# A change to a kernel

A Trainium2 kernel in raw Bass. Each change is traced through the code before it is run; then its result is given, and at the end why.

## The inputs

From the reference program:

~~~python
kernel_name = 'mk_adj_resnorm_d2_adj_r2_b9aadf'
_drawn_inputs = setup_inputs
def setup_inputs(seed: int=0):
    np.random.seed(seed)
    _w = jnp.asarray
    def _rec_inputs():
        import jax
        import jax.numpy as jnp
        _gk = jax.random.key(seed)
        x = 7.22e-05 + 1 * jax.random.normal(jax.random.fold_in(_gk, 1), (16, 512, 256), jnp.float32)
        _a = jax.random.bernoulli(jax.random.fold_in(_gk, 2), 0.00390625, (16, 512, 512))
        _a = jnp.logical_or(_a, jnp.swapaxes(_a, -1, -2))
        _a = jnp.logical_or(_a, jnp.eye(512, dtype=bool))
        _af = _a.astype(jnp.float32)
        _af = _af * jax.random.uniform(jax.random.fold_in(_gk, 3), (16, 512, 512), jnp.float32, 0.05, 1)
        adj = _af
        return (x, adj)
    x, adj = _rec_inputs()
    def _L0_gnn_setup():
        import jax, jax.numpy as jnp
        import numpy as np
        key = jax.random.key(seed)
        k1, k2, k3 = jax.random.split(key, 3)
        B, N, F, D = (8, 1024, 256, 256)
        x = jax.random.normal(k1, (B, N, F), dtype=jnp.float32)
        a = jax.random.uniform(k2, (B, N, N), dtype=jnp.float32)
        kernel = jax.random.normal(k3, (F, D), dtype=jnp.float32) * (1.0 / np.sqrt(F))
        return {'x': x, 'a': a, 'kernel': kernel}
    _L0_gnn_all = _L0_gnn_setup()
    _L0_gnn_in = {k: v for k, v in _L0_gnn_all.items() if k in ('kernel',)}
    del _L0_gnn_all
    def _L1_gnn_setup():
        import jax, jax.numpy as jnp
        import numpy as np
        B, N, D = (8, 1024, 256)
        key = jax.random.key(seed)
        ks = jax.random.split(key, 8)
        scale = 0.5 / np.sqrt(D)
        x = jax.random.normal(ks[0], (B, N, D), dtype=jnp.float32)
        adj = jax.random.uniform(ks[1], (B, N, N), dtype=jnp.float32)
        Wq_w = jax.random.normal(ks[2], (D, D), dtype=jnp.float32) * scale
        Wk_w = jax.random.normal(ks[3], (D, D), dtype=jnp.float32) * scale
        Wv_w = jax.random.normal(ks[4], (D, D), dtype=jnp.float32) * scale
        Wq_b = jnp.zeros((D,), dtype=jnp.float32)
        Wk_b = jnp.zeros((D,), dtype=jnp.float32)
        Wv_b = jnp.zeros((D,), dtype=jnp.float32)
        return {'x': x, 'adj': adj, 'Wq_w': Wq_w, 'Wq_b': Wq_b, 'Wk_w': Wk_w, 'Wk_b': Wk_b, 'Wv_w': Wv_w, 'Wv_b': Wv_b}
    _L1_gnn_all = _L1_gnn_setup()
    _L1_gnn_in = {k: v for k, v in _L1_gnn_all.items() if k in ('Wq_w', 'Wq_b', 'Wk_w', 'Wk_b', 'Wv_w', 'Wv_b')}
    del _L1_gnn_all
    return {'x': x, 'adj': adj, 'L0_gnn_kernel': _L0_gnn_in['kernel'], 'L1_gnn_Wq_w': _L1_gnn_in['Wq_w'], 'L1_gnn_Wq_b': _L1_gnn_in['Wq_b'], 'L1_gnn_Wk_w': _L1_gnn_in['Wk_w'], 'L1_gnn_Wk_b': _L1_gnn_in['Wk_b'], 'L1_gnn_Wv_w': _L1_gnn_in['Wv_w'], 'L1_gnn_Wv_b': _L1_gnn_in['Wv_b']}
def setup_inputs(seed=0):
    import zlib
    import numpy as np
    out = dict(_drawn_inputs(seed))
    spreads = {'L1_gnn_Wq_b': (0.0, 0.1), 'L1_gnn_Wk_b': (0.0, 0.1), 'L1_gnn_Wv_b': (0.0, 0.1)}
    factors = {}
    for name, (base, spread) in spreads.items():
        noise = np.random.default_rng([zlib.crc32(name.encode()), seed]).standard_normal(out[name].shape)
        drawn = base * np.exp(spread * noise) if base else spread * noise
        out[name] = jnp.asarray(drawn.astype(out[name].dtype))
    for name, factor in factors.items():
        out[name] = (out[name] * factor).astype(out[name].dtype)
    return out
~~~

## The kernel

This version passes the check below. Parts that the changes do not touch are left out, as marked.

~~~python
import concourse.bass as bass
from concourse import mybir
from contextlib import ExitStack
P = 128
GRAPHS = 16
NODES = 512
FEATURES = 256
BLOCKS = NODES // P
CHUNKS = FEATURES // P
HALF = NODES // 2
VCOLS = FEATURES + 2
BANK = 512
EPS = 1e-5
COPIES = 64
def build(nc, x, adj_t, w0, wq_bq, wk, wv_t, bq_rep, bk_rep, bv_rep, identity, out):
    f32, f32r = mybir.dt.float32, mybir.dt.float32r
    ALU, ACT, AX = mybir.AluOpType, mybir.ActivationFunctionType, mybir.AxisListType
    with ExitStack() as ctx:
        def sbuf(name, shape, dtype=f32):
            return ctx.enter_context(nc.sbuf_tensor(name, shape, dtype))
        def sem(name):
            return ctx.enter_context(nc.semaphore(name))
        adj = sbuf("adj", [P, 2, BLOCKS, NODES])
        xin = sbuf("xin", [P, 2, BLOCKS, FEATURES])
        adj_h = sbuf("adj_h", [P, BLOCKS, NODES], f32r)
        adj_l = sbuf("adj_l", [P, BLOCKS, NODES], f32r)
        x_h = sbuf("x_h", [P, BLOCKS, FEATURES], f32r)
        x_l = sbuf("x_l", [P, BLOCKS, FEATURES], f32r)
        warm = sbuf("warm", [P, HALF], f32r)
        t_h = sbuf("t_h", [P, CHUNKS, NODES], f32r)
        t_l = sbuf("t_l", [P, CHUNKS, NODES], f32r)
        r = sbuf("r", [P, BLOCKS, FEATURES])
        x1 = sbuf("x1", [P, BLOCKS, FEATURES])
        x1b = sbuf("x1b", [P, BLOCKS, FEATURES])
        x1t_h = sbuf("x1t_h", [P, CHUNKS, NODES], f32r)
        x1t_l = sbuf("x1t_l", [P, CHUNKS, NODES], f32r)
        y_h = sbuf("y_h", [P, CHUNKS, NODES], f32r)
        y_l = sbuf("y_l", [P, CHUNKS, NODES], f32r)
        v_h = sbuf("v_h", [P, BLOCKS, VCOLS], f32r)
        v_l = sbuf("v_l", [P, BLOCKS, VCOLS], f32r)
        c_key = sbuf("c_key", [P, BLOCKS])
        expo = sbuf("expo", [P, BLOCKS, NODES])
        wgt = sbuf("wgt", [P, BLOCKS, NODES])
        wgt_h = sbuf("wgt_h", [P, BLOCKS, NODES], f32r)
        wgt_l = sbuf("wgt_l", [P, BLOCKS, NODES], f32r)
        u = sbuf("u", [P, BLOCKS, FEATURES])
        yout = sbuf("yout", [P, 2, BLOCKS, FEATURES])
        x_abs = sbuf("x_abs", [P, BLOCKS, FEATURES])
        x_sum = sbuf("x_sum", [P, BLOCKS])
        neg_half = sbuf("neg_half", [P, BLOCKS])
        stats1 = sbuf("stats1", [P, BLOCKS, 6])
# ... lines 52 to 78 left out
        psum = ctx.enter_context(nc.psum_tensor("psum", [P, 8, BANK], f32))
        Y_BANK = [4, 5]
        V_BANK = [6, 7, 2, 3]
        S_BANK = [4, 5, 0, 1]
        O_BANK = [2, 3]
        Q_BANK = [4, 5, 6, 7]
        X1T_BANK = [2, 3]
        T_BANK = [0, 1]
        FOLD_BANK = [4, 5]
        BIAS_BANK = 6
        WARM_BANK = 7
        x_in = [sem("x_in0"), sem("x_in1")]
        x0_in = [sem(f"x0_in{k}") for k in range(BLOCKS)]
        adj_in = [[sem(f"adj_in{k}_{p}") for p in range(2)] for k in range(BLOCKS)]
        stored = [sem("stored0"), sem("stored1")]
        last_stored = [sem(f"last_stored{n}") for n in range(3)]
        w0_in, wk_in, wq_in, wv_in, bv_in, id_in = (
            sem(n) for n in ("w0_in", "wk_in", "wq_in", "wv_in", "bv_in", "id_in"))
        bk_in, bqr_in = sem("bk_in"), sem("bqr_in")
        warm_set, const_set, w0h_out, w0l_out = sem("warm_set"), sem("const_set"), sem("w0h_out"), sem("w0l_out")
        fold_mm, bias_mm, bias_out = sem("fold_mm"), sem("bias_mm"), sem("bias_out")
        wqkh_out, wqkl_out = sem("wqkh_out"), sem("wqkl_out")
        wvc_out, wvh_out, wvl_out = sem("wvc_out"), sem("wvh_out"), sem("wvl_out")
        x0h_out, x0l_out = sem("x0h_out"), sem("x0l_out")
        xh_out, xl_out = sem("xh_out"), sem("xl_out")
        adjh_out, adjl_out = sem("adjh_out"), sem("adjl_out")
        t_mm, th_out, tl_out = sem("t_mm"), sem("th_out"), sem("tl_out")
        o_mm, r_out = sem("o_mm"), sem("r_out")
        xsum_out = sem("xsum_out")
        mv1_out, var1_out = sem("mv1_out"), sem("var1_out")
# ... lines 109 to 114 left out
        c_out = sem("c_out")
        s_mm, exp_out = sem("s_mm"), sem("exp_out")
        wgt_out, wgth_out, wgtl_out = sem("wgt_out"), sem("wgth_out"), sem("wgtl_out")
        q_mm, rsum_out, u_out = sem("q_mm"), sem("rsum_out"), sem("u_out")
        mv2_out, var2_out, rstd2_out, shift2_out = sem("mv2_out"), sem("var2_out"), sem("rstd2_out"), sem("shift2_out")
        norm_out, norm_out_dve = sem("norm_out"), sem("norm_out_dve")
        def reach(engine, semaphore, i, m, each, nth):
            value = m * each + nth
            if isinstance(i, int):
                if i * each + value > 0:
                    engine.wait_ge(semaphore, i * each + value)
            else:
                engine.wait_ge(semaphore, i * each + value)
        def reach_dma(engine, by_parity, i, m, earlier=0):
            value = 16 * (m // 2 + 1 - earlier)
            if isinstance(i, int):
                if 8 * i + value > 0:
                    engine.wait_ge(by_parity[m % 2], 8 * i + value)
            else:
                engine.wait_ge(by_parity[m % 2], i * 8 + value)
        def exists(i, m):
            return not isinstance(i, int) or 0 <= i + m < GRAPHS
        def is_first(i, m):
            return isinstance(i, int) and i + m == 0
        def is_last(i, m):
            return isinstance(i, int) and i + m == GRAPHS - 1
        def each_turn(engine, turn):
            for b in range(-2, 2):
                turn(0, b)
            with engine.Fori(1, GRAPHS // 2 - 2) as pair:
                for m in range(2):
                    turn(pair * 2, m)
            for b in range(GRAPHS - 4, GRAPHS + 1):
                turn(0, b)
        def graph(dram, i, m):
            return dram[bass.ds(i + m, 1), :, :].rearrange("g p n -> (g p) n")
        def passes(high, low, moving_high, moving_low):
            return ((high, moving_high), (high, moving_low), (low, moving_high))
        def low_last(high, low, moving_high, moving_low):
            return ([(high, mv, c) for c in range(CHUNKS) for mv in (moving_high, moving_low)]
                    + [(low, moving_high, c) for c in range(CHUNKS)])
        block = ctx.enter_context(nc.Block())
        @block.sync
        def _(sp):
            def load_x(i, m):
                sp.dma_start(xin[:, m % 2].rearrange("p k f -> p (k f)"), graph(x, i, m)).then_inc(x_in[m % 2], 16)
            def store_last(part, blocks):
                cols = slice(blocks[0] * FEATURES, (blocks[-1] + 1) * FEATURES)
                sp.dma_start(out[GRAPHS - 1, :, cols],
                             yout[:, (GRAPHS - 1) % 2, blocks[0]:blocks[-1] + 1, :].rearrange("p k f -> p (k f)")
                             ).then_inc(last_stored[part], 16)
            def load_adj(i, m, k):
                sp.dma_start(adj[:, m % 2, k, :], graph(adj_t, i, m)[:, k * NODES:(k + 1) * NODES]
                             ).then_inc(adj_in[k][m % 2], 16)
            for k in range(BLOCKS):
                sp.dma_start(xin[:, 0, k, :], x[0, :, k * FEATURES:(k + 1) * FEATURES]).then_inc(x0_in[k], 16)
                load_adj(0, 0, k)
            for tile, dram, loaded in ((w0_f, w0, w0_in), (wk_f, wk, wk_in), (wq_f, wq_bq, wq_in)):
                sp.dma_start(tile[:, :, :].rearrange("p k f -> p (k f)"), dram).then_inc(loaded, 16)
            load_x(0, 1)
            sp.dma_start(bkr[:, :, :].rearrange("p k f -> p (k f)"), bk_rep).then_inc(bk_in, 16)
            sp.dma_start(bqr[:, :, :].rearrange("p k f -> p (k f)"), bq_rep).then_inc(bqr_in, 16)
            for k in range(BLOCKS):
                load_adj(0, 1, k)
            sp.dma_start(ident[:, :], identity).then_inc(id_in, 16)
            sp.dma_start(wv_f[:, :, :].rearrange("p k f -> p (k f)"), wv_t).then_inc(wv_in, 16)
            sp.dma_start(bv[:, :], bv_rep).then_inc(bv_in, 16)
            def turn(i, m):
                if exists(i, m) and exists(i, m + 2):
                    for k in range(BLOCKS):
                        reach(sp, wgt_out, i, m, 4, k + 1)
                        load_adj(i, m + 2, k)
                if exists(i, m - 1):
                    if is_last(i, m - 1):
                        for k in (2, 3):
                            sp.wait_ge(norm_out_dve, k - 1)
                            store_last(k - 1, (k,))
                    else:
                        reach(sp, norm_out, i, m - 1, 2, 2)
                        sp.dma_start(graph(out, i, m - 1), yout[:, (m - 1) % 2].rearrange("p k f -> p (k f)")
                                     ).then_inc(stored[(m - 1) % 2], 16)
                if exists(i, m + 1) and exists(i, m + 3):
                    reach(sp, r_out, i, m + 1, 2, 2)
                    load_x(i, m + 3)
                if is_last(i, m):
                    sp.wait_ge(norm_out, 2 * GRAPHS - 1)
                    store_last(0, (0, 1))
            each_turn(sp, turn)
            sp.wait_ge(stored[0], 16 * GRAPHS // 2)
            sp.wait_ge(stored[1], 16 * (GRAPHS // 2 - 1))
            for part in range(3):
                sp.wait_ge(last_stored[part], 16)
        @block.tensor
        def _(pe):
            def fold_weights():
                pe.wait_ge(wk_in, 16)
                pe.wait_ge(wq_in, 16)
                for c in range(CHUNKS):
                    for o in range(CHUNKS):
                        last = nc.tensor.matmul(psum[:, FOLD_BANK[c], 0:VCOLS], wk_f[:, o, c * P:(c + 1) * P],
                                                wq_f[:, o, :], start=(o == 0), stop=(o == CHUNKS - 1))
                last.then_inc(fold_mm, 1)
            def fold_biases():
                pe.wait_ge(bk_in, 16)
                pe.wait_ge(bqr_in, 16)
                for c in range(CHUNKS):
                    for o in range(CHUNKS):
                        nc.tensor.matmul(psum[:, BIAS_BANK, c * COPIES:(c + 1) * COPIES], wq_f[:, o, c * P:(c + 1) * P],
                                         bkr[:, o, :], start=(o == 0), stop=(o == CHUNKS - 1))
                for o in range(CHUNKS):
                    last = nc.tensor.matmul(psum[:, BIAS_BANK, CHUNKS * COPIES:(CHUNKS + 1) * COPIES], bqr[:, o, :],
                                            bkr[:, o, :], start=(o == 0), stop=(o == CHUNKS - 1))
                last.then_inc(bias_mm, 1)
            def make_y(i, m):
                def add_high(fo, c):
                    for w in (wqk_h, wqk_l):
                        nc.tensor.matmul(psum[:, Y_BANK[fo], :], w[:, c, fo * P:(fo + 1) * P], x1t_h[:, c, :],
                                         start=(c == 0 and w is wqk_h), stop=False)
                def add_low(fo, c):
                    return nc.tensor.matmul(psum[:, Y_BANK[fo], :], wqk_h[:, c, fo * P:(fo + 1) * P], x1t_l[:, c, :],
                                            start=False, stop=(c == CHUNKS - 1))
                reach(pe, u_out, i, m - 1, 4, 2)
# ... lines 237 to 248 left out
            def make_v(i, m):
                reach(pe, u_out, i, m - 1, 4, 4)
                for k in range(BLOCKS):
                    rows = slice(k * P, (k + 1) * P)
                    for n, (st, mv, c) in enumerate(low_last(x1t_h, x1t_l, wv_h, wv_l)):
                        last = nc.tensor.matmul(psum[:, V_BANK[k], 0:VCOLS], st[:, c, rows], mv[:, c, :],
                                                start=(n == 0), stop=(n == 3 * CHUNKS - 1))
                    if k % 2:
                        last.then_inc(v_mm, 1)
            def make_scores(i, m):
                reach(pe, yh_out, i, m, 2, 2)
                reach(pe, yl_out, i, m, 2, 2)
                for k in range(BLOCKS):
                    if k == 2 and exists(i, m + 1):
                        reach(pe, tl_out, i, m + 1, 2, 2)
                    rows = slice(k * P, (k + 1) * P)
                    for n, (st, mv, c) in enumerate(low_last(y_h, y_l, x1t_h, x1t_l)):
                        last = nc.tensor.matmul(psum[:, S_BANK[k], :], st[:, c, rows], mv[:, c, :],
                                                start=(n == 0), stop=(n == 3 * CHUNKS - 1))
                    last.then_inc(s_mm, 1)
            def add_to_t(f, k):
                cols = slice(f * P, (f + 1) * P)
                for n, (st, mv) in enumerate(passes(x_h, x_l, adj_h, adj_l)):
                    last = nc.tensor.matmul(psum[:, T_BANK[f], :], st[:, k, cols], mv[:, k, :],
                                            start=(k == 0 and n == 0), stop=(k == BLOCKS - 1 and n == 2))
                return last
            def make_first_t():
                for k in range(BLOCKS):
                    pe.wait_ge(x0h_out, k + 1)
                    pe.wait_ge(x0l_out, k + 1)
                    pe.wait_ge(adjh_out, k + 1)
                    pe.wait_ge(adjl_out, k + 1)
                    for f in range(CHUNKS):
                        last = add_to_t(f, k)
                        if k == BLOCKS - 1:
                            last.then_inc(t_mm, 1)
            def make_t(i, m, f):
                if f == 0:
                    reach(pe, xh_out, i, m, 1, 0)
                    reach(pe, xl_out, i, m, 1, 0)
                    reach(pe, exp_out, i, m - 2, 4, 4)
                for k in range(BLOCKS):
                    if f == 0:
                        reach(pe, adjh_out, i, m, 4, k + 1)
                        reach(pe, adjl_out, i, m, 4, k + 1)
                    last = add_to_t(f, k)
                last.then_inc(t_mm, 1)
# ... lines 296 to 323 left out
            def make_x1t(i, m, half):
                reach(pe, x1_out, i, m, 2, half + 1)
                for c in range(CHUNKS):
                    for k in (2 * half, 2 * half + 1):
                        if c == 0 and k % 2:
                            reach(pe, x1_out_act, i, m, 2, half + 1)
                        last = nc.tensor.transpose(psum[:, X1T_BANK[c], k * P:(k + 1) * P],
                                                   x1[:, k, c * P:(c + 1) * P], ident[:, :])
                    if half == 1:
                        last.then_inc(x1t_mm, 1)
            def keep_warm(products):
                for _ in range(products):
                    nc.tensor.matmul(psum[:, WARM_BANK, 0:HALF], warm[:, 0:P], warm[:, :], start=True, stop=True)
            pe.wait_ge(warm_set, 1)
            keep_warm(19)
            def turn(i, m):
                if exists(i, m):
                    if is_first(i, m):
                        pe.wait_ge(wqkh_out, 1)
                        pe.wait_ge(wqkl_out, 1)
                        pe.wait_ge(wvc_out, 1)
                        pe.wait_ge(bias_out, 1)
                    make_y(i, m)
                    if is_first(i, m):
                        pe.wait_ge(wvh_out, 1)
                        pe.wait_ge(wvl_out, 1)
                    make_v(i, m)
                    make_scores(i, m)
                if exists(i, m + 1):
                    if is_first(i, m + 1):
                        pe.wait_ge(w0h_out, 1)
                        pe.wait_ge(w0l_out, 1)
                    make_o(i, m + 1)
                    if is_first(i, m + 1):
                        fold_weights()
                        fold_biases()
                if is_last(i, m):
                    make_attention(i, m, range(BLOCKS), (0, 1))
                    make_attention(i, m, (0, 1), (2, 3))
                    make_attention(i, m, (2,), (2, 3))
                    make_attention(i, m, (3,), (2, 3))
                elif exists(i, m):
                    for q in range(3):
                        make_attention(i, m, (q,))
                    if exists(i, m + 2):
                        make_attention(i, m, (3,))
                if is_first(i, m + 2):
                    make_first_t()
                elif exists(i, m + 2):
                    make_t(i, m + 2, 0)
                if exists(i, m + 1):
                    if is_first(i, m + 1):
                        pe.wait_ge(id_in, 16)
                    make_x1t(i, m + 1, 0)
                    if exists(i, m) and not exists(i, m + 2):
                        make_attention(i, m, (3,), (0,))
                    make_x1t(i, m + 1, 1)
                    if exists(i, m) and not exists(i, m + 2):
                        make_attention(i, m, (3,), range(1, BLOCKS))
                if exists(i, m + 2) and not is_first(i, m + 2):
                    make_t(i, m + 2, 1)
            each_turn(pe, turn)
        @block.scalar
        def _(act):
            flat = lambda t: t[:, :, :].rearrange("p a b -> p (a b)")
            nc.scalar.preload_act_table(ACT.Exp)
            def split_x(i, m):
                reach_dma(act, x_in, i, m, earlier=(m + 1) % 2)
                nc.scalar.activation(x_h[:, :, :], xin[:, m % 2], ACT.Copy).then_inc(xh_out, 1)
            def split_adj(i, m, k):
                reach_dma(act, adj_in[k], i, m)
                nc.scalar.activation(adj_h[:, k, :], adj[:, m % 2, k, :], ACT.Copy).then_inc(adjh_out, 1)
            def split_t(i, m, f):
                reach(act, t_mm, i, m, 2, f + 1)
                nc.scalar.activation(t_h[:, f, :], psum[:, T_BANK[f], :], ACT.Copy).then_inc(th_out, 1)
            def sum_x(i, m):
                for k in range(BLOCKS):
                    last = nc.scalar.activation(x_abs[:, k, :], xin[:, m % 2, k, :], ACT.Abs,
                                                accum_out=x_sum[:, k:k + 1])
                last.then_inc(xsum_out, 1)
            for k in range(BLOCKS):
                act.wait_ge(x0_in[k], 16)
                nc.scalar.activation(x_h[:, k], xin[:, 0, k], ACT.Copy).then_inc(x0h_out, 1)
                split_adj(0, 0, k)
            def normalise(i, m, pair):
                reach(act, shift2_out, i, m, 2, pair + 1)
                if pair == 0:
                    reach_dma(act, stored, i, m - 2)
                for k in (2 * pair, 2 * pair + 1):
                    last = nc.scalar.activation(yout[:, m % 2, k, :], u[:, k, :], ACT.Identity,
                                                bias=shift2[:, k:k + 1], scale=rstd2[:, k:k + 1])
                last.then_inc(norm_out, 1)
            def scale_x1(i, m, half):
                k = 2 * half + 1
                reach(act, shift1_out, i, m, 2, half + 1)
                nc.scalar.activation(x1[:, k, :], r[:, k, :], ACT.Identity, bias=shift1[:, k:k + 1],
                                     scale=mrstd1[:, k:k + 1]).then_inc(x1_out_act, 1)
            def turn(i, m):
                now, after, later = exists(i, m), exists(i, m + 1), exists(i, m + 2)
                if after:
                    split_t(i, m + 1, 1)
                if now:
                    for fo in range(CHUNKS):
                        if is_first(i, m) and fo == 0:
                            act.wait_ge(bias_out, 1)
                        reach(act, y_mm, i, m, 2, fo + 1)
                        nc.scalar.activation(y_h[:, fo, :], psum[:, Y_BANK[fo], :], ACT.Identity,
                                             bias=y_bias[:, fo:fo + 1]).then_inc(yh_out, 1)
                if later and not is_first(i, m + 2):
                    split_x(i, m + 2)
                if is_first(i, m + 2):
                    act.wait_ge(w0_in, 16)
                    nc.scalar.activation(flat(w0_h), flat(w0_f), ACT.Copy).then_inc(w0h_out, 1)
                if now:
                    for pair in range(2):
                        reach(act, v_mm, i, m, 2, pair + 1)
                        b = V_BANK[2 * pair]
                        nc.scalar.activation(v_h[:, 2 * pair:2 * pair + 2, 0:FEATURES], psum[:, b:b + 2, 0:FEATURES],
                                             ACT.Copy).then_inc(vh_out, 1)
                def split_weights(k):
                    reach(act, wgt_out, i, m, 4, k + 1)
                    nc.scalar.activation(wgt_h[:, k, :], wgt[:, k, :], ACT.Copy).then_inc(wgth_out, 1)
                if now:
                    reach(act, c_out, i, m, 1, 1)
                    for k in range(BLOCKS):
                        reach(act, s_mm, i, m, 4, k + 1)
                        nc.scalar.activation(expo[:, k, :], psum[:, S_BANK[k], :], ACT.Exp,
                                             bias=c_key[:, k:k + 1]).then_inc(exp_out, 1)
                        if k:
                            split_weights(k - 1)
                    split_weights(BLOCKS - 1)
                if is_first(i, m + 1):
                    act.wait_ge(fold_mm, 1)
                    nc.scalar.activation(wqk_h[:, :, :], psum[:, FOLD_BANK[0]:FOLD_BANK[0] + 2, 0:FEATURES],
                                         ACT.Copy).then_inc(wqkh_out, 1)
                if later and not is_first(i, m + 2):
                    split_adj(i, m + 2, 0)
                    split_adj(i, m + 2, 1)
                if exists(i, m - 1) and not is_last(i, m - 1):
                    normalise(i, m - 1, 0)
                    normalise(i, m - 1, 1)
                if later and not is_first(i, m + 2):
                    split_adj(i, m + 2, 2)
                if after:
                    scale_x1(i, m + 1, 0)
                if later and not is_first(i, m + 2):
                    split_adj(i, m + 2, 3)
                if after:
                    scale_x1(i, m + 1, 1)
                if later:
                    split_t(i, m + 2, 0)
                if after:
                    for c in range(CHUNKS):
                        reach(act, x1t_mm, i, m + 1, 2, c + 1)
                        nc.scalar.activation(x1t_h[:, c, :], psum[:, X1T_BANK[c], :], ACT.Copy).then_inc(x1th_out, 1)
                if later:
                    sum_x(i, m + 2)
                if is_first(i, m + 1):
                    act.wait_ge(wvc_out, 1)
                    nc.scalar.activation(flat(wv_h), flat(wv_f), ACT.Copy).then_inc(wvh_out, 1)
                if is_last(i, m):
                    normalise(i, m, 0)
            each_turn(act, turn)
        @block.vector
        def _(dve):
            as32 = lambda ap: ap.bitcast(f32)
            nc.vector.memset(as32(warm[:, :]), 0.0).then_inc(warm_set, 1)
            nc.vector.memset(neg_half[:, :], -0.5).then_inc(const_set, 1)
            nc.vector.memset(as32(v_h[:, :, FEATURES:FEATURES + 1]), 1.0)
            nc.vector.memset(as32(v_h[:, :, FEATURES + 1:VCOLS]), 0.0)
            nc.vector.memset(as32(v_l[:, :, FEATURES:VCOLS]), 0.0)
            def split_t(i, m, f):
                reach(dve, th_out, i, m, 2, f + 1)
                nc.vector.tensor_tensor(t_l[:, f, :], psum[:, T_BANK[f], :], as32(t_h[:, f, :]),
                                        ALU.subtract).then_inc(tl_out, 1)
            def invert_sums(i, m, queries):
                for q in queries:
                    reach(dve, q_mm, i, m, 4, q + 1)
                    nc.vector.reciprocal(rsum[:, q:q + 1], psum[:, Q_BANK[q], FEATURES:FEATURES + 1]).then_inc(rsum_out, 1)
            def add_attention(i, m, queries):
                if queries[0] == 0:
                    reach(dve, x1b_out, i, m, 1, 1)
                for q in queries:
                    reach(dve, rsum_out, i, m, 4, q + 1)
                    nc.vector.scalar_tensor_tensor(u[:, q, :], psum[:, Q_BANK[q], 0:FEATURES], rsum[:, q:q + 1],
                                                   x1b[:, q, :], ALU.mult, ALU.add).then_inc(u_out, 1)
            def sum_statistics(i, m, queries):
                for q in queries:
                    reach(dve, u_out, i, m, 4, q + 1)
                    nc.vector.bn_stats(stats2[:, q, :], u[:, q, :])
            def find_variances(i, m, pairs):
                dve.drain()
                for pair in pairs:
                    for q in (2 * pair, 2 * pair + 1):
                        last = nc.vector.bn_aggr(mv2[:, q, :], stats2[:, q, :])
                    last.then_inc(mv2_out, 1)
                for pair in pairs:
                    blocks = slice(2 * pair, 2 * pair + 2)
                    reach(dve, mv2_out, i, m, 2, pair + 1)
                    nc.vector.tensor_scalar(var2[:, blocks], mv2[:, blocks, 1], EPS, None, ALU.add).then_inc(var2_out, 1)
            def find_shift(i, m, pair):
                blocks = slice(2 * pair, 2 * pair + 2)
                reach(dve, rstd2_out, i, m, 2, pair + 1)
                nc.vector.scalar_tensor_tensor(shift2[:, blocks], mv2[:, blocks, 0], -1.0, rstd2[:, blocks],
                                               ALU.mult, ALU.mult).then_inc(shift2_out, 1)
            def turn(i, m):
                now, after, later = exists(i, m), exists(i, m + 1), exists(i, m + 2)
                finish = exists(i, m - 1) and not is_last(i, m - 1)
                if exists(i, m - 1) and is_last(i, m - 1):
                    invert_sums(i, m - 1, (2, 3))
                    dve.wait_ge(norm_out, 2 * GRAPHS - 2)
                    add_attention(i, m - 1, (2, 3))
                    find_shift(i, m - 1, 0)
# ... lines 537 to 543 left out
                if is_first(i, m + 2):
                    for k in range(BLOCKS):
                        dve.wait_ge(adjh_out, k + 1)
                        nc.vector.tensor_tensor(adj_l[:, k, :], adj[:, 0, k, :], as32(adj_h[:, k, :]),
                                                ALU.subtract).then_inc(adjl_out, 1)
                if after:
                    split_t(i, m + 1, 1)
                for fo in range(CHUNKS):
                    if finish:
                        sum_statistics(i, m - 1, (2 * fo, 2 * fo + 1))
                    if now:
                        reach(dve, yh_out, i, m, 2, fo + 1)
                        nc.vector.scalar_tensor_tensor(y_l[:, fo, :], psum[:, Y_BANK[fo], :], y_bias[:, fo:fo + 1],
                                                       as32(y_h[:, fo, :]), ALU.add, ALU.subtract).then_inc(yl_out, 1)
                if finish:
                    find_variances(i, m - 1, (0, 1))
                if now:
                    for pair in range(2):
                        reach(dve, vh_out, i, m, 2, pair + 1)
                        b = V_BANK[2 * pair]
                        if pair == 1:
                            for p, col in ((0, V_BANK[0]), (1, V_BANK[2])):
                                last = nc.vector.tensor_scalar(c_key[:, 2 * p:2 * p + 2], psum[:, col:col + 2, FEATURES],
                                                               bqbk[:, 0:1], None, ALU.add)
                            last.then_inc(c_out, 1)
                        nc.vector.tensor_tensor(v_l[:, 2 * pair:2 * pair + 2, 0:FEATURES], psum[:, b:b + 2, 0:FEATURES],
                                                as32(v_h[:, 2 * pair:2 * pair + 2, 0:FEATURES]),
                                                ALU.subtract).then_inc(vl_out, 1)
                if finish:
                    find_shift(i, m - 1, 0)
                    find_shift(i, m - 1, 1)
                def split_weights(k):
                    reach(dve, wgth_out, i, m, 4, k + 1)
                    nc.vector.tensor_tensor(wgt_l[:, k, :], wgt[:, k, :], as32(wgt_h[:, k, :]),
                                            ALU.subtract).then_inc(wgtl_out, 1)
                if now:
                    for k in range(BLOCKS):
                        reach(dve, exp_out, i, m, 4, k + 1)
                        nc.vector.tensor_tensor(wgt[:, k, :], expo[:, k, :], adj[:, m % 2, k, :],
                                                ALU.mult).then_inc(wgt_out, 1)
                        if k:
                            split_weights(k - 1)
                    split_weights(BLOCKS - 1)
                if after:
                    for half in range(2):
                        blocks = slice(2 * half, 2 * half + 2)
                        reach(dve, o_mm, i, m + 1, 2, half + 1)
                        nc.vector.scalar_tensor_tensor(r[:, blocks, :].rearrange("p k f -> p (k f)"),
                                                       psum[:, O_BANK[half], :], 0.0,
                                                       xin[:, (m + 1) % 2, blocks, :].rearrange("p k f -> p (k f)"),
                                                       ALU.max, ALU.add).then_inc(r_out, 1)
                        reach(dve, r_out, i, m + 1, 2, half + 1)
                        for k in (2 * half, 2 * half + 1):
                            nc.vector.bn_stats(stats1[:, k, :], r[:, k, :])
# ... lines 598 to 616 left out
                if is_last(i, m):
                    dve.wait_ge(norm_out, 2 * GRAPHS - 3)
                    invert_sums(i, m, (0, 1))
                    add_attention(i, m, (0, 1))
                elif now:
                    reach(dve, norm_out, i, m - 1, 2, 2)
                    invert_sums(i, m, range(BLOCKS))
                    add_attention(i, m, range(BLOCKS))
                if later:
                    split_t(i, m + 2, 0)
                if is_first(i, m + 1):
                    dve.wait_ge(wqkh_out, 1)
                    nc.vector.tensor_tensor(wqk_l[:, :, :], psum[:, FOLD_BANK[0]:FOLD_BANK[0] + 2, 0:FEATURES],
                                            as32(wqk_h[:, :, :]), ALU.subtract).then_inc(wqkl_out, 1)
                    dve.wait_ge(bias_mm, 1)
                    nc.vector.tensor_copy(bqbk[:, :], psum[:, BIAS_BANK, CHUNKS * COPIES:CHUNKS * COPIES + 1])
                    nc.vector.tensor_copy(y_bias[:, :], psum[:, BIAS_BANK, 0:CHUNKS * COPIES:COPIES]).then_inc(bias_out, 1)
                if after:
                    for c in range(CHUNKS):
                        reach(dve, x1th_out, i, m + 1, 2, c + 1)
                        nc.vector.tensor_tensor(x1t_l[:, c, :], psum[:, X1T_BANK[c], :], as32(x1t_h[:, c, :]),
                                                ALU.subtract).then_inc(x1tl_out, 1)
                if is_first(i, m + 1):
                    dve.wait_ge(wv_in, 16)
                    nc.vector.tensor_copy(wv_f[:, :, FEATURES],
                                          psum[:, FOLD_BANK[0]:FOLD_BANK[0] + 2, FEATURES]).then_inc(wvc_out, 1)
                if is_last(i, m):
                    sum_statistics(i, m, (0, 1))
                    find_variances(i, m, (0,))
            each_turn(dve, turn)
        @block.gpsimd
        def _(pool):
            flat = lambda t: t[:, :, :].rearrange("p a b -> p (a b)")
            as32 = lambda ap: ap.bitcast(f32)
            def split_x(i, m):
                reach(pool, xh_out, i, m, 1, 0)
                nc.gpsimd.tensor_tensor(x_l[:, :, :], xin[:, m % 2], as32(x_h[:, :, :]),
                                        ALU.subtract).then_inc(xl_out, 1)
            def split_adj(i, m, blocks):
                for k in blocks:
                    reach(pool, adjh_out, i, m, 4, k + 1)
                    nc.gpsimd.tensor_tensor(adj_l[:, k, :], adj[:, m % 2, k, :], as32(adj_h[:, k, :]),
                                            ALU.subtract).then_inc(adjl_out, 1)
            def find_deviation(i, m, pair):
                blocks = slice(2 * pair, 2 * pair + 2)
                reach(pool, var2_out, i, m, 2, pair + 1)
                nc.gpsimd.tensor_tensor(rstd2[:, blocks], var2[:, blocks], neg_half[:, blocks],
                                        ALU.pow).then_inc(rstd2_out, 1)
            def find_first_deviation(i, m, half):
                blocks = slice(2 * half, 2 * half + 2)
                reach(pool, var1_out, i, m, 2, half + 1)
                nc.gpsimd.tensor_tensor(rstd1[:, blocks], var1[:, blocks], neg_half[:, blocks],
                                        ALU.pow).then_inc(rstd1_out, 1)
            for k in range(BLOCKS):
                pool.wait_ge(x0h_out, k + 1)
                nc.gpsimd.tensor_tensor(x_l[:, k], xin[:, 0, k], as32(x_h[:, k]), ALU.subtract).then_inc(x0l_out, 1)
            pool.wait_ge(w0h_out, 1)
            nc.gpsimd.tensor_tensor(flat(w0_l), flat(w0_f), as32(flat(w0_h)), ALU.subtract).then_inc(w0l_out, 1)
            pool.wait_ge(const_set, 1)
            def turn(i, m):
                loads = exists(i, m + 2) and not is_first(i, m + 2)
                if exists(i, m):
                    if is_first(i, m):
                        pool.wait_ge(bv_in, 16)
                    reach(pool, x1_out, i, m, 2, 2)
                    reach(pool, x1_out_act, i, m, 2, 2)
                    reach(pool, u_out, i, m - 1, 4, 4)
                    nc.gpsimd.tensor_tensor(x1b[:, :, :], x1[:, :, :],
                                            bv[:, :].unsqueeze(1).to_broadcast([P, BLOCKS, FEATURES]),
                                            ALU.add).then_inc(x1b_out, 1)
                if exists(i, m - 1):
                    if not is_last(i, m - 1):
                        find_deviation(i, m - 1, 0)
                    find_deviation(i, m - 1, 1)
                if loads:
                    split_x(i, m + 2)
                    split_adj(i, m + 2, (0, 1))
                if exists(i, m + 1):
                    find_first_deviation(i, m + 1, 0)
                if loads:
                    split_adj(i, m + 2, (2,))
                if exists(i, m + 1):
                    find_first_deviation(i, m + 1, 1)
                if loads:
                    split_adj(i, m + 2, (3,))
                if is_first(i, m + 1):
                    pool.wait_ge(wvh_out, 1)
                    nc.gpsimd.tensor_tensor(flat(wv_l), flat(wv_f), as32(flat(wv_h)), ALU.subtract).then_inc(wvl_out, 1)
                if is_last(i, m):
                    find_deviation(i, m, 0)
            each_turn(pool, turn)
def kernel(x, adj, L0_gnn_kernel, L1_gnn_Wq_w, L1_gnn_Wq_b, L1_gnn_Wk_w, L1_gnn_Wk_b, L1_gnn_Wv_w, L1_gnn_Wv_b):
    import numpy as np
    import concourse.bacc as bacc
    from concourse import mybir as mb
    from concourse.bass_utils import run_bass_kernel_spmd
    def by_partition(a):
        a = np.asarray(a)
        *lead, rows, n = a.shape
        a = a.reshape(*lead, rows // P, P, n)
        return np.ascontiguousarray(np.moveaxis(a, -3, -2).reshape(*lead, P, rows // P * n))
    wv_t = np.asarray(L1_gnn_Wv_w).T
    wv_t = np.concatenate([wv_t, np.zeros((FEATURES, VCOLS - FEATURES), wv_t.dtype)], axis=1)
    bq = np.asarray(L1_gnn_Wq_b)[:, None]
    wq_bq = np.concatenate([np.asarray(L1_gnn_Wq_w), bq, np.zeros_like(bq)], axis=1)
    ins = {
        "x": by_partition(x),
        "adj_t": by_partition(np.swapaxes(np.asarray(adj), 1, 2)),
        "w0": by_partition(L0_gnn_kernel),
        "wq_bq": by_partition(wq_bq),
# ... lines 727 to 734 left out
    args = [nc.dram_tensor(f"in_{n}", a.shape, mb.dt.from_np(a.dtype), kind="ExternalInput").ap() for n, a in ins.items()]
    out = nc.dram_tensor("out", (GRAPHS, P, BLOCKS * FEATURES), mb.dt.float32, kind="ExternalOutput").ap()
# ... lines 737 to 741 left out
~~~

## The check

Each version is built for the chip and then run in the instruction-level simulator with its race detector on. The run must end, and the outputs must be finite and agree with the reference within bounds. A version can fail by a data race, a semaphore race, a deadlock, NaN or inf, wrong values, a read of memory that it has not written, or a refusal by the build. The simulator fills memory that was never written with NaN and refuses most reads of bytes that still belong to an earlier tile. The race detector takes semaphore waits and drains, with what follows from them, as order. Queue order serves between TensorE's matmuls and transposes, except in the row-tile case below; on another engine it does not order a compute instruction's write after an earlier compute instruction's read, whatever the distance. It also counts as data races, when nothing orders them, two engines on one PSUM bank and 32-partition quadrant, reads included; two matmuls from different row tiles of one tiling mode into one bank and quadrant; and two Pool instructions in which different Q7 cores both read or both write the same 16 partitions, the cores being counted from each operand's start partition. A wait on an engine's compute instruction covers its earlier compute instructions. Most reads of SBUF or PSUM bytes last written under another tensor's name are refused, padding included.

## Change 1, to the kernel above

~~~diff
--- before.py
+++ after.py
@@ -12,6 +12,8 @@
 BANK = 512
 EPS = 1e-5
 COPIES = 64
+RING = 3
+SIX = 6
 def build(nc, x, adj_t, w0, wq_bq, wk, wv_t, bq_rep, bk_rep, bv_rep, identity, out):
     f32, f32r = mybir.dt.float32, mybir.dt.float32r
     ALU, ACT, AX = mybir.AluOpType, mybir.ActivationFunctionType, mybir.AxisListType
@@ -20,7 +22,7 @@
             return ctx.enter_context(nc.sbuf_tensor(name, shape, dtype))
         def sem(name):
             return ctx.enter_context(nc.semaphore(name))
-        adj = sbuf("adj", [P, 2, BLOCKS, NODES])
+        adj = sbuf("adj", [P, RING, BLOCKS, NODES])
         xin = sbuf("xin", [P, 2, BLOCKS, FEATURES])
         adj_h = sbuf("adj_h", [P, BLOCKS, NODES], f32r)
         adj_l = sbuf("adj_l", [P, BLOCKS, NODES], f32r)
@@ -39,7 +41,6 @@
         v_h = sbuf("v_h", [P, BLOCKS, VCOLS], f32r)
         v_l = sbuf("v_l", [P, BLOCKS, VCOLS], f32r)
         c_key = sbuf("c_key", [P, BLOCKS])
-        expo = sbuf("expo", [P, BLOCKS, NODES])
         wgt = sbuf("wgt", [P, BLOCKS, NODES])
         wgt_h = sbuf("wgt_h", [P, BLOCKS, NODES], f32r)
         wgt_l = sbuf("wgt_l", [P, BLOCKS, NODES], f32r)
@@ -89,7 +90,7 @@
         WARM_BANK = 7
         x_in = [sem("x_in0"), sem("x_in1")]
         x0_in = [sem(f"x0_in{k}") for k in range(BLOCKS)]
-        adj_in = [[sem(f"adj_in{k}_{p}") for p in range(2)] for k in range(BLOCKS)]
+        adj_in = [[sem(f"adj_in{k}_{p}") for p in range(RING)] for k in range(BLOCKS)]
         stored = [sem("stored0"), sem("stored1")]
         last_stored = [sem(f"last_stored{n}") for n in range(3)]
         w0_in, wk_in, wq_in, wv_in, bv_in, id_in = (
@@ -121,17 +122,18 @@
         def reach(engine, semaphore, i, m, each, nth):
             value = m * each + nth
             if isinstance(i, int):
-                if i * each + value > 0:
-                    engine.wait_ge(semaphore, i * each + value)
+                if value > 0:
+                    engine.wait_ge(semaphore, value)
             else:
-                engine.wait_ge(semaphore, i * each + value)
-        def reach_dma(engine, by_parity, i, m, earlier=0):
-            value = 16 * (m // 2 + 1 - earlier)
+                engine.wait_ge(semaphore, i * (SIX * each) + value)
+        def reach_dma(engine, by_turn, i, m, earlier=0):
+            depth = len(by_turn)
+            value = 16 * (m // depth + 1 - earlier)
             if isinstance(i, int):
-                if 8 * i + value > 0:
-                    engine.wait_ge(by_parity[m % 2], 8 * i + value)
+                if value > 0:
+                    engine.wait_ge(by_turn[m % depth], value)
             else:
-                engine.wait_ge(by_parity[m % 2], i * 8 + value)
+                engine.wait_ge(by_turn[m % depth], i * (16 * SIX // depth) + value)
         def exists(i, m):
             return not isinstance(i, int) or 0 <= i + m < GRAPHS
         def is_first(i, m):
@@ -141,13 +143,13 @@
         def each_turn(engine, turn):
             for b in range(-2, 2):
                 turn(0, b)
-            with engine.Fori(1, GRAPHS // 2 - 2) as pair:
-                for m in range(2):
-                    turn(pair * 2, m)
-            for b in range(GRAPHS - 4, GRAPHS + 1):
+            with engine.Fori(0, 2) as i:
+                for m in range(2, 2 + SIX):
+                    turn(i, m)
+            for b in range(GRAPHS - 2, GRAPHS + 1):
                 turn(0, b)
         def graph(dram, i, m):
-            return dram[bass.ds(i + m, 1), :, :].rearrange("g p n -> (g p) n")
+            return dram[bass.ds(i * SIX + m, 1), :, :].rearrange("g p n -> (g p) n")
         def passes(high, low, moving_high, moving_low):
             return ((high, moving_high), (high, moving_low), (low, moving_high))
         def low_last(high, low, moving_high, moving_low):
@@ -164,8 +166,8 @@
                              yout[:, (GRAPHS - 1) % 2, blocks[0]:blocks[-1] + 1, :].rearrange("p k f -> p (k f)")
                              ).then_inc(last_stored[part], 16)
             def load_adj(i, m, k):
-                sp.dma_start(adj[:, m % 2, k, :], graph(adj_t, i, m)[:, k * NODES:(k + 1) * NODES]
-                             ).then_inc(adj_in[k][m % 2], 16)
+                sp.dma_start(adj[:, m % RING, k, :], graph(adj_t, i, m)[:, k * NODES:(k + 1) * NODES]
+                             ).then_inc(adj_in[k][m % RING], 16)
             for k in range(BLOCKS):
                 sp.dma_start(xin[:, 0, k, :], x[0, :, k * FEATURES:(k + 1) * FEATURES]).then_inc(x0_in[k], 16)
                 load_adj(0, 0, k)
@@ -182,8 +184,10 @@
             def turn(i, m):
                 if exists(i, m) and exists(i, m + 2):
                     for k in range(BLOCKS):
-                        reach(sp, wgt_out, i, m, 4, k + 1)
+                        reach(sp, wgt_out, i, m - 1, 4, k + 1)
                         load_adj(i, m + 2, k)
+                    reach(sp, r_out, i, m, 2, 2)
+                    load_x(i, m + 2)
                 if exists(i, m - 1):
                     if is_last(i, m - 1):
                         for k in (2, 3):
@@ -193,9 +197,6 @@
                         reach(sp, norm_out, i, m - 1, 2, 2)
                         sp.dma_start(graph(out, i, m - 1), yout[:, (m - 1) % 2].rearrange("p k f -> p (k f)")
                                      ).then_inc(stored[(m - 1) % 2], 16)
-                if exists(i, m + 1) and exists(i, m + 3):
-                    reach(sp, r_out, i, m + 1, 2, 2)
-                    load_x(i, m + 3)
                 if is_last(i, m):
                     sp.wait_ge(norm_out, 2 * GRAPHS - 1)
                     store_last(0, (0, 1))
@@ -392,7 +393,7 @@
                 nc.scalar.activation(x_h[:, :, :], xin[:, m % 2], ACT.Copy).then_inc(xh_out, 1)
             def split_adj(i, m, k):
                 reach_dma(act, adj_in[k], i, m)
-                nc.scalar.activation(adj_h[:, k, :], adj[:, m % 2, k, :], ACT.Copy).then_inc(adjh_out, 1)
+                nc.scalar.activation(adj_h[:, k, :], adj[:, m % RING, k, :], ACT.Copy).then_inc(adjh_out, 1)
             def split_t(i, m, f):
                 reach(act, t_mm, i, m, 2, f + 1)
                 nc.scalar.activation(t_h[:, f, :], psum[:, T_BANK[f], :], ACT.Copy).then_inc(th_out, 1)
@@ -420,8 +421,12 @@
                                      scale=mrstd1[:, k:k + 1]).then_inc(x1_out_act, 1)
             def turn(i, m):
                 now, after, later = exists(i, m), exists(i, m + 1), exists(i, m + 2)
+                loads = later and not is_first(i, m + 2)
                 if after:
                     split_t(i, m + 1, 1)
+                if loads:
+                    split_adj(i, m + 2, 0)
+                    split_adj(i, m + 2, 1)
                 if now:
                     for fo in range(CHUNKS):
                         if is_first(i, m) and fo == 0:
@@ -429,7 +434,8 @@
                         reach(act, y_mm, i, m, 2, fo + 1)
                         nc.scalar.activation(y_h[:, fo, :], psum[:, Y_BANK[fo], :], ACT.Identity,
                                              bias=y_bias[:, fo:fo + 1]).then_inc(yh_out, 1)
-                if later and not is_first(i, m + 2):
+                if loads:
+                    split_adj(i, m + 2, 2)
                     split_x(i, m + 2)
                 if is_first(i, m + 2):
                     act.wait_ge(w0_in, 16)
@@ -447,7 +453,7 @@
                     reach(act, c_out, i, m, 1, 1)
                     for k in range(BLOCKS):
                         reach(act, s_mm, i, m, 4, k + 1)
-                        nc.scalar.activation(expo[:, k, :], psum[:, S_BANK[k], :], ACT.Exp,
+                        nc.scalar.activation(wgt[:, k, :], psum[:, S_BANK[k], :], ACT.Exp,
                                              bias=c_key[:, k:k + 1]).then_inc(exp_out, 1)
                         if k:
                             split_weights(k - 1)
@@ -456,19 +462,13 @@
                     act.wait_ge(fold_mm, 1)
                     nc.scalar.activation(wqk_h[:, :, :], psum[:, FOLD_BANK[0]:FOLD_BANK[0] + 2, 0:FEATURES],
                                          ACT.Copy).then_inc(wqkh_out, 1)
-                if later and not is_first(i, m + 2):
-                    split_adj(i, m + 2, 0)
-                    split_adj(i, m + 2, 1)
+                if loads:
+                    split_adj(i, m + 2, 3)
                 if exists(i, m - 1) and not is_last(i, m - 1):
                     normalise(i, m - 1, 0)
                     normalise(i, m - 1, 1)
-                if later and not is_first(i, m + 2):
-                    split_adj(i, m + 2, 2)
                 if after:
                     scale_x1(i, m + 1, 0)
-                if later and not is_first(i, m + 2):
-                    split_adj(i, m + 2, 3)
-                if after:
                     scale_x1(i, m + 1, 1)
                 if later:
                     split_t(i, m + 2, 0)
@@ -579,7 +579,7 @@
                 if now:
                     for k in range(BLOCKS):
                         reach(dve, exp_out, i, m, 4, k + 1)
-                        nc.vector.tensor_tensor(wgt[:, k, :], expo[:, k, :], adj[:, m % 2, k, :],
+                        nc.vector.tensor_tensor(wgt[:, k, :], wgt[:, k, :], adj[:, m % RING, k, :],
                                                 ALU.mult).then_inc(wgt_out, 1)
                         if k:
                             split_weights(k - 1)
@@ -655,7 +655,7 @@
             def split_adj(i, m, blocks):
                 for k in blocks:
                     reach(pool, adjh_out, i, m, 4, k + 1)
-                    nc.gpsimd.tensor_tensor(adj_l[:, k, :], adj[:, m % 2, k, :], as32(adj_h[:, k, :]),
+                    nc.gpsimd.tensor_tensor(adj_l[:, k, :], adj[:, m % RING, k, :], as32(adj_h[:, k, :]),
                                             ALU.subtract).then_inc(adjl_out, 1)
             def find_deviation(i, m, pair):
                 blocks = slice(2 * pair, 2 * pair + 2)
@@ -684,21 +684,18 @@
                     nc.gpsimd.tensor_tensor(x1b[:, :, :], x1[:, :, :],
                                             bv[:, :].unsqueeze(1).to_broadcast([P, BLOCKS, FEATURES]),
                                             ALU.add).then_inc(x1b_out, 1)
+                if loads:
+                    split_adj(i, m + 2, (0, 1, 2))
                 if exists(i, m - 1):
                     if not is_last(i, m - 1):
                         find_deviation(i, m - 1, 0)
                     find_deviation(i, m - 1, 1)
                 if loads:
                     split_x(i, m + 2)
-                    split_adj(i, m + 2, (0, 1))
+                    split_adj(i, m + 2, (3,))
                 if exists(i, m + 1):
                     find_first_deviation(i, m + 1, 0)
-                if loads:
-                    split_adj(i, m + 2, (2,))
-                if exists(i, m + 1):
                     find_first_deviation(i, m + 1, 1)
-                if loads:
-                    split_adj(i, m + 2, (3,))
                 if is_first(i, m + 1):
                     pool.wait_ge(wvh_out, 1)
                     nc.gpsimd.tensor_tensor(flat(wv_l), flat(wv_f), as32(flat(wv_h)), ALU.subtract).then_inc(wvl_out, 1)
~~~

### Trace

1. Hunks in order.
- `RING = 3`, `SIX = 6` are added.
- `adj` goes from two slots to three; `expo` goes away.
- `adj_in` has three semaphores per block.
- `reach` and `reach_dma` scale the loop variable by six turns; `reach_dma` takes its depth from the list length.
- `each_turn` now unrolls turns -2..1, loops `Fori(0, 2)` over m = 2..7, and unrolls 14..16. `graph` uses `i * SIX + m`.
- SP: `load_adj` indexes by `RING`, waits on `wgt_out` of m-1, and `load_x(i, m + 2)` replaces `load_x(i, m + 3)`.
- ACT: the splits of `adj` move ahead; exp writes `wgt`.
- DVE: `wgt` is multiplied in place.
- Pool: `adj` blocks 0..2 are split before `find_deviation`, block 3 before both `find_first_deviation` calls.

2. Turn coverage. i = 0 gives turns 2..7, i = 1 gives 8..13, then 14, 15, 16; all turns -2..16 occur once. In the loop `exists` is always true; the largest index is turn 13's graph 15, which exists. The slots `m % 2` and `m % RING` stay right because 6 is a multiple of both.

3. Wait arithmetic. `reach` gives i*6*each + m*each + nth, so turn 8 (i = 1, m = 2) with each 4 and nth 1 asks 24 + 8 + 1 = 33 = 8*4 + 1. For `adj_in`, 96 // 3 = 32 per i. Graph 10 is the fourth load of slot 1 (1, 4, 7, 10): i = 1, m = 4 gives 32 + 16*(1+1) = 64 = 4*16. For `x_in`, 48 per i: graph 10 is even, graph 0 came through `x0_in`, so graphs 2, 4, 6, 8, 10 make 80; i = 1, m = 4 gives 48 + 16*(2+1-1) = 80. For `stored`, normalising graph 1 in turn 2 asks `stored[1]` at i*48 + 16*(-1//2+1) = 0, and graph 7 asks 48, the stores of 1, 3 and 5. The old loop's first trip also formed 0 (pair 1: 16 - 16). All agree.

4. Space. `adj` gains 4*512*4 = 8192 bytes per partition and `expo` gives back 8192. Four semaphores more leaves the visible names near a hundred, against the 256 on the core, of which some are reserved.

5. Does `load_adj(i, m + 2, k)` overwrite a block still read? Graph m+2 uses the slot of graph m-1. The wait `reach(sp, wgt_out, i, m - 1, 4, k + 1)` covers the DVE product of m-1. That product waited on `exp_out`, hence on `s_mm` and on the earlier `make_t` of m-1, which waited on `adjh_out` and `adjl_out`; so ACT's and Pool's reads are finished too. Turn 0: value is at most 0, no wait, slot 2 is fresh. Turn 1: graph 3 into slot 0 waits `wgt_out` at 1..4. Turn 13: graph 15 into slot 0 waits 4*12+k+1, graph 12. The previous DMA on the same `adj_in` is inside the same chain, so no two loads share a semaphore in flight.

6. x loads. Graph g still waits for `r_out` of g-2. `r` on DVE comes after DVE's `split_t(g-2, 1)` wait on `th_out`, which on ACT stands after `sum_x` of g-2. Pool's read of `xin` is behind `xl_out`, then PE's `make_t`, then `o_mm`. Loads for 2..15 occur at turns 0..13; 0 and 1 are in the prologue.

7. Does the early `split_adj(i, m + 2, 0)` overwrite `adj_h` while PE reads graph m+1? Just before it ACT runs `split_t(i, m + 1, 1)`, which waits `t_mm` at 2(m+1)+2, the end of `make_t(m+1, 1)`. PE had waited `adjl_out` for all four blocks, so the reads of `adj_h` by Pool (DVE for graph 0) are covered as well. At turn -1 this is `t_mm` 2, both halves of `make_first_t`. The same wait covers `x_h`. Pool's new `adj_l` and `x_l` writes follow `adjh_out`/`xh_out`, so they inherit it. In `adjl_out` the four DVE increments precede any Pool increment through that chain: no mixed count.

8. In-place `wgt`. ACT's exp of graph m+1 block k writes bytes that, for graph m, ACT read for `wgt_h` and DVE read for `wgt_l`. ACT's queue order does not count for write after read, so is there a semaphore? Before the exps ACT does `reach(act, c_out, i, m, 1, 1)`. For m+1 that increment comes from DVE in turn m+1, after all four `split_weights` of turn m; those waited on `wgth_out`, ACT's own reads. Both reads are ordered before the write. DVE's product then waits `exp_out`, and ACT's split waits `wgt_out` for the same block. The product's output and first input are the same access pattern, fp32 in SBUF with a second SBUF tensor at the same start partition: legal, and each element is read before it is written in one stream. `wgt` is first written by exp before any read.

9. Deadlock through Pool's new order. In turn m, Pool waits `adjh_out` for block 2 before `find_deviation(m-1)`. ACT issues block 2 after both `y_h`, which need `y_mm(m)`; `make_y` visibly needs `u_out(m-1)`, from DVE's turn m-1 (part of `make_y` is left out). ACT also needs `adj_in` from SP turn m, which needs `wgt_out(m-1)` and the store of m-2, both from turn m-1. DVE reaches `yl` and `find_variances` without Pool's `rstd2`, then `find_shift` waits. Pool gets past block 2, computes `rstd2`, and DVE goes on to the products.

10. Block 3 on ACT follows the exps and `split_weights(3)`, which need DVE's products, which need only `find_shift`. Pool's `split_x` needs `xh_out`, from ACT ahead of `v_h`, and SP's `load_x` needs `r_out(m)` from turn m-1. `find_first_deviation(m+1)` then runs, and ACT's `scale_x1(m+1)` stands after block 3. Turn -1: block 3 follows `fold_mm`, which needs `make_o(0)` and so `w0l_out`, issued by Pool before its turns. No cycle closes.

11. Lost implied order from moved increments. `make_t(m+2, 0)` writes banks 0 and 1, read by exp; it waits `exp_out` explicitly, not through `adjh_out`. Writing `rstd2` needs the reads by `normalise(m-2)` finished: DVE waited `norm_out(m-2)` at the end of turn m-1, before `var2_out(m-1)`. Writing `x1` after Pool's `x1b` read: `shift1_out` should come through `rstd1_out`, behind `x1b` in Pool; its producer is in left-out lines, and neither end of that link was moved relative to the other.

12. Tail. Turns 14 and 15 load nothing; turn 16 stores the last two blocks. `stored[0]` reaches 128 with eight even graphs and `stored[1]` 112 with seven. The constants on `norm_out` are untouched.

13. Weighing. No fault was met in counts, slots or order. The riskiest new access is exp writing `wgt` over the previous graph's weights; `reach(act, c_out, i, m, 1, 1)` closes it, with DVE's waits on `wgth_out`. Left-out parts of `make_attention`, `make_o`, `make_y` and the DVE `turn` are the remaining doubt. The forecast is that the version should pass.

Verdict before the run: it passes the check (chance of passing: 90 in 100).

### Result

The version passed the check. It also gave the right result on a Trainium2 chip.

## Why change 1 passed

A near version failed with a semaphore race:

~~~text
SemaphoreRace: SP (I-73) increments semaphore 106:adj_in0_0 from 16 to 32 and is not ordered after Activation (I-2618)'s wait for it >= 16, which can be met by SP (I-53) (incremented it to 16) and also by this update: on hardware the wait may pass after either.
~~~

From that version to this one:

~~~diff
--- before.py
+++ after.py
@@ -168,5 +168,5 @@
             def load_adj(i, m, k):
                 sp.dma_start(adj[:, m % RING, k, :], graph(adj_t, i, m)[:, k * NODES:(k + 1) * NODES]
-                             ).then_inc(adj_in[k][m % 2], 16)
+                             ).then_inc(adj_in[k][m % RING], 16)
             for k in range(BLOCKS):
                 sp.dma_start(xin[:, 0, k, :], x[0, :, k * FEATURES:(k + 1) * FEATURES]).then_inc(x0_in[k], 16)
~~~

The delicate place is the third `adj` slot. For graph 2, SP's wait `reach(sp, wgt_out, i, m - 1, 4, k + 1)` forms values from -3 to 0, so no wait is issued and that load can fly beside graph 0's.

This is safe because graph 2 has its own slot and its own semaphore: `.then_inc(adj_in[k][m % RING], 16)` uses index 2, while ACT waits on index 0 for graph 0. The next increment of index 0 is graph 3's. It waits for graph 0's `wgt_out`, a product that comes, through `exp_out`, `s_mm` and `adjh_out`, after ACT's wait for graph 0.

The near version kept `adj_in[k][m % 2]`. Its message shows one SP update taking `adj_in0_0` from 16 to 32, not ordered after Activation's wait for at least 16. I-53 is likely graph 0's load and I-73 graph 2's. Full counts of two DMAs then meet one wait. The Trainium skill's DMA page states the same rule: one semaphore per in-flight slot, because partial counts of a later DMA can fill an earlier wait.

In place, `wgt` is kept right by `reach(act, c_out, i, m, 1, 1)`: DVE increments it after its previous `split_weights`, which waited on `wgth_out`.

The trace in hindsight. Step 5 decided it: "no two loads share a semaphore in flight" is the property that the near version broke, though the trace never asked what the old index would do. Steps 3 and 8 closed the counts and the reuse of `wgt`.

Step 4 is loose in "the visible names near a hundred": the printed lines create 72 semaphores, the twelve of `adj_in` included, and use 14 more names that left-out lines create. Step 10 is false in "which need only find_shift": each product also waits on `exp_out`, and DVE's queue first waits on `vh_out`. Step 11 is false in "`make_t(m+2, 0)` writes banks 0 and 1": with `T_BANK[f]` that call writes bank 0 alone, and `make_t(i, m + 2, 1)`, later in PE's queue, writes bank 1. None of these changes the finding.

Steps 9 and 11 rested partly on left-out lines, in `make_y` and in the producer of `shift1_out`. The pass settles that no deadlock or reported race sits there in this run; the chip result was right too.

To carry over. When a DMA ring gets another slot, check that the increment's index, the wait's index and the slot's index all use the new depth, and that each later load on a semaphore is ordered after the earlier wait on it or after the increments which that wait counted.
